# A change to a kernel

A Trainium2 kernel in raw Bass. Each change is traced through the code before it is run; then its result is given, and at the end why.

## The inputs

From the reference program:

~~~python
kernel_name = 'mk_prb_d1_jaxref_r8_18a394'
~~~

The reference program's inputs, by name, type and shape:

~~~text
L0_attn_x: float32 [8, 512, 128]
L0_attn_c_attn_w: float32 [384, 128]
L0_attn_c_attn_b: float32 [384]
L0_attn_q2l_w: float32 [32, 8]
L0_attn_q2l_b: float32 [32]
L0_attn_kv2l_w: float32 [32, 8]
L0_attn_kv2l_b: float32 [32]
L0_attn_l2o_w: float32 [8, 32]
L0_attn_l2o_b: float32 [8]
L0_attn_wqk_w: float32 [32, 32]
L0_attn_wqk_b: float32 [32]
L0_attn_cproj_w: float32 [128, 128]
L0_attn_cproj_b: float32 [128]
L0_ffn_router_w: float32 [7, 128]
L0_ffn_routing_bias: float32 [7]
L0_ffn_sw1: float32 [352, 128]
L0_ffn_sw2: float32 [128, 352]
L0_ffn_sw3: float32 [352, 128]
L0_ffn_ew1: float32 [7, 352, 128]
L0_ffn_ew2: float32 [7, 128, 352]
L0_ffn_ew3: float32 [7, 352, 128]
~~~

## The kernel

This version passes the check below. Parts that the changes do not touch are left out, as marked.

~~~python
import numpy as np
import concourse.bass as bass
from concourse import mybir
from contextlib import ExitStack
F32 = mybir.dt.float32
F32R = mybir.dt.float32r
BF16 = mybir.dt.bfloat16
I32 = mybir.dt.int32
U32 = mybir.dt.uint32
ALU = mybir.AluOpType
ACT = mybir.ActivationFunctionType
AX = mybir.AxisListType
B, T, C = 8, 512, 128
H = 16
HD = C // H
L = 32
I = 352
E = 7
P = 128
N = B * T
NT = N // P
HG = P // L
G_PER_PAIR = H // HG
PAIRS = B // 2
PT = 2 * T
QT = T // P
STEPS = PAIRS * H
GROUPS = STEPS // HG
SLOTS = 8
KROWS = 3 * L
SROWS = KROWS + 2
VW = HD + 1
PW = [T, T, T // 2, P]
POFF = [0, T, 2 * T, 2 * T + T // 2]
PCOLS = sum(PW)
IC = [P, P, I - 2 * P]
PA_USES, PB_USES = 5, 6
ETILES = NT + E - 1
ETABLE = ETILES + 2
MASKED = -3.0e38
SCALE = float(L) ** -0.5
CONSTS = ["ident", "mask", "cosr", "sinr", "sumsel", "tri", "ones", "rank", "thresh", "tileno"]
def shape_constants():
# ... lines 44 to 55 left out
    return {
        "ident": np.eye(P, dtype=np.float32),
        "mask": mask,
        "cosr": np.ascontiguousarray(np.tile(cos, (HG, 1)).astype(np.float32)),
        "sinr": np.ascontiguousarray(np.tile(sin * sign, (HG, 1)).astype(np.float32)),
# ... lines 61 to 67 left out
def build(nc, d, out):
    ctx = ExitStack()
    with ctx:
        def keep(name, shape, dt):
            return ctx.enter_context(nc.sbuf_tensor(name, shape, dt))
        def sem(name):
            return ctx.enter_context(nc.semaphore(name))
        bank = [ctx.enter_context(nc.psum_tensor(f"bank{i}", [P, 512], F32)) for i in range(8)]
        xn_rows = nc.dram_tensor("xn_rows", [N, C], F32, kind="Internal").ap()
        sorted_x = nc.dram_tensor("sorted_x", [ETABLE * P, C], F32, kind="Internal").ap()
        sorted_y = nc.dram_tensor("sorted_y", [ETILES * P, C], F32, kind="Internal").ap()
        mixed = nc.dram_tensor("mixed", [N, C], F32, kind="Internal").ap()
        ident = keep("ident_sb", [P, P], F32)
        xnT = keep("xnT", [C, N], F32)
        pos = keep("pos", [P, NT], U32)
        w_shared = keep("w_shared", [P, NT], F32)
        w_expert = keep("w_expert", [P, NT], F32)
        tile_expert = keep("tile_expert", [P, ETABLE], I32)
        attn_stack = ExitStack()
        with attn_stack:
            def sb(name, shape, dt):
                return attn_stack.enter_context(nc.sbuf_tensor(name, shape, dt))
# ... lines 90 to 107 left out
def prologue(nc, d, bank, sem, ident, xnT, pos, w_shared, w_expert, tile_expert, wf, biases, wqk, wqk_b, wvT, wout,
             const_row, cosr, sinr, mask, sumsel, xn_rows, sorted_x):
    tmp = ExitStack()
    with tmp:
        def sb(name, shape, dt):
            return tmp.enter_context(nc.sbuf_tensor(name, shape, dt))
# ... lines 114 to 145 left out
        before = sb("before", [P, E], F32)
# ... lines 147 to 182 left out
        XB = NT // 4
        X3 = d["x"].rearrange("(t p) c -> p t c", p=P)
        FOLD = [(wqk_nat[:], d["wqk_nat"]), (spread[:], d["spread"])]
        REST = [(kvT[:], d["kvT"]), (oproj[:], d["oproj"]), (bqkv[:], d["bqkv"]), (lat_b[:], d["lat_b"]),
# ... lines 187 to 191 left out
        with nc.Block() as block:
            @block.sync
            def _(sp):
                sp.dma_start(ident[:], d["ident"]).then_inc(first_in, 16)
                for i in range(4):
                    sp.dma_start(x[:, XB * i:XB * (i + 1), :], X3[:, XB * i:XB * (i + 1), :]).then_inc(x_in[i], 16)
                for dst, src in REST[4:]:
                    sp.dma_start(dst, src).then_inc(rest_in, 16)
                sp.wait_ge(xn_ready, NT)
                sp.dma_start(xn_rows.rearrange("(t p) c -> p t c", p=P), x[:]).then_inc(xn_stored, 16)
                sp.wait_ge(xn_stored, 16)
                sp.wait_ge(zero_rows, 16 * (ETABLE // 4))
            @block.gpsimd
            def _(pool):
                nc.gpsimd.memset(zeros[:], 0.0).then_inc(zeros_set, 1)
                pool.wait_ge(zeros_set, 1)
                for i in range(ETABLE // 4):
                    pool.dma_start(sorted_x[4 * P * i:4 * P * (i + 1), :].rearrange("(p a) c -> p (a c)", p=P),
                                   zeros[:]).then_inc(zero_rows, 16)
            @block.scalar
            def _(act):
                for dst, src in FOLD:
                    act.dma_start(dst, src).then_inc(fold_in, 16)
                for dst, src in REST[:4]:
                    act.dma_start(dst, src).then_inc(rest_in, 16)
                for k in range(4):
                    act.wait_ge(fold_ready, k + 1)
                    nc.scalar.copy(wf[:, k, 0, :], bank[4 + k][:]).then_inc(fold_high, 1)
                act.wait_ge(norm_step, 2)
                nc.scalar.activation(sd[:], sd[:], ACT.Sqrt).then_inc(sd_ready, 1)
                for i in range(NT // 4):
                    act.wait_ge(xt_ready, 4 * i + 4)
                    nc.scalar.copy(xnT[:, 512 * i:512 * (i + 1)], bank[i % 2][:]).then_inc(xt_copied, 1)
                act.wait_ge(l_clipped, 1)
                nc.scalar.activation(pr[:], lg[:], ACT.Exp, scale=-1.0).then_inc(neg_exp, 1)
            @block.tensor
            def _(pe):
                pe.wait_ge(fold_in, 32)
                for k in range(4):
                    nc.tensor.matmul(bank[4 + k][:], wqk_nat[:, k // 2, :], spread[:, k, :],
                                     start=True, stop=True).then_inc(fold_ready, 1)
                pe.wait_ge(rest_in, 16 * len(REST))
                for k in range(5):
                    for g in range(G_PER_PAIR):
                        at = k * G_PER_PAIR + g
                        kind, col = (k, k // 2) if k < 4 else (2, 2)
                        last = nc.tensor.matmul(bank[3][:, at:at + 1], spread[:, kind, P * g:P * (g + 1)],
                                                bqkv[:, col:col + 1], start=True, stop=True)
                last.then_inc(bias_ready, 1)
                for g in range(G_PER_PAIR):
                    last = nc.tensor.matmul(bank[2][:, 0:C], oproj[:, g, :], kvT[:, g, :],
                                            start=(g == 0), stop=(g == G_PER_PAIR - 1))
                last.then_inc(m1_ready, 1)
                pe.wait_ge(vec, 2)
                for g in range(G_PER_PAIR):
                    at = 4 * G_PER_PAIR + g
                    last = nc.tensor.matmul(bank[2][:, C:C + 1], oproj[:, g, :], biases[:, at:at + 1],
                                            start=(g == 0), stop=(g == G_PER_PAIR - 1))
                last.then_inc(o_ready, 1)
                pe.wait_ge(o_spread, 2)
                nc.tensor.matmul(bank[2][:, 2 * C:3 * C], m1T[:], cprojT[:], start=True, stop=True)
                nc.tensor.matmul(bank[2][:, 3 * C:4 * C], o_rep[:], cprojT[:], start=True,
                                 stop=True).then_inc(wout_ready, 1)
                pe.wait_ge(first_in, 16)
                for t in range(NT):
                    pe.wait_ge(xn_ready, t + 1)
                    if t % 4 == 0 and t >= 8:
                        pe.wait_ge(xt_copied, t // 4 - 1)
                    nc.tensor.transpose(bank[t // 4 % 2][:, P * (t % 4):P * (t % 4 + 1)], x[:, t, :],
                                        ident[:]).then_inc(xt_ready, 1)
                pe.wait_ge(bias_used, 1)
                for t in range(NT):
                    pe.wait_ge(xt_copied, t // 4 + 1)
                    last = nc.tensor.matmul(bank[3][:, E * t:E * (t + 1)], xnT[:, P * t:P * (t + 1)], routerT[:],
                                            start=True, stop=True)
                last.then_inc(logits_ready, 1)
                pe.wait_ge(onehot_ready, 1)
                pe.wait_ge(fold_low, 4)
                nc.tensor.matmul(bank[4][:, 0:E * NT], tri[:], oh[:].rearrange("p e t -> p (e t)"),
                                 start=True, stop=True)
                nc.tensor.matmul(bank[5][:, 0:E * NT], ones[:], oh[:].rearrange("p e t -> p (e t)"),
                                 start=True, stop=True).then_inc(prefix_ready, 1)
# ... lines 274 to 276 left out
                def chain(ins):
                    chained[0] += 1
                    ins.then_inc(vec, 1)
                    dve.wait_ge(vec, chained[0])
# ... lines 281 to 358 left out
def attention(nc, d, bank, sem, sb, ident, xnT, pos, xH, xL, wf, biases, wqk, wqk_b, wvT, wout, const_row, cosr,
# ... lines 360 to 381 left out
    S = bank[0:2]
    ST = bank[2:4]
    Y, PA, PB, M = bank[4], bank[5], bank[6], bank[7]
# ... lines 385 to 396 left out
    y_copied, z_ready, rz_ready, z_used = sem("y_copied"), sem("z_ready"), sem("rz_ready"), sem("z_used")
# ... lines 398 to 401 left out
    FIRST, LAST = -2 * HG - 2, STEPS + 5
    def chunk(n):
        G = n // HG + 2
        return (G, n % HG) if 0 <= G < GROUPS and n >= -2 * HG else (None, None)
    def split_pair(n):
        return (n + 10) // H if (n + 10) % H == 0 and (n + 10) // H < PAIRS else None
    def out_part(n):
        pair, part = n // H - 1, n % H - 1
        return (pair, part) if 0 <= pair < PAIRS and 0 <= part < 4 else (None, None)
    with nc.Block() as block:
        @block.sync
        def _(sp):
            for n in range(FIRST, LAST):
                m = n + HG
                if 0 <= m < STEPS:
                    G, h, slot = m // HG, m % HG, m % SLOTS
                    if h == 0:
                        sp.wait_ge(kh_ready, G + 1)
                        sp.wait_ge(kl_ready, G + 1)
                        sp.wait_ge(qh_ready, 2 * G + 2)
                        sp.wait_ge(pa_used, PA_USES * G + 5)
                        sp.wait_ge(pb_used, PB_USES * G + 6)
                    if m == 0:
                        sp.wait_ge(set_up, 4)
                    if m >= SLOTS:
                        sp.wait_ge(st_ready, 8 * (m - SLOTS) + 8)
                    rows = slice(L * h, L * h + L)
                    for r, (kd, qd) in enumerate(((dKH, dQH), (dKL, dQH), (dKH, dQL))):
                        sp.dma_start(Kst[L * r:L * r + L, slot, :].bitcast(F32), kd[rows, G % 2, :].bitcast(F32)).then_inc(filled[slot], 16)
                        sp.dma_start(Qst[L * r:L * r + L, slot, :].bitcast(F32), qd[rows, G % 2, :].bitcast(F32)).then_inc(filled[slot], 16)
                if 0 <= n < NT:
                    if n >= 4:
                        sp.wait_ge(row_sorted[n % 4], 16 * (n // 4))
                    sp.dma_start(xrow[:, n % 4, :], xn_rows[P * n:P * (n + 1), :]).then_inc(row_in[n % 4], 16)
                m = n + 1
                if 0 <= m < STEPS:
                    sp.wait_ge(negT_copied, m + 1)
                    if m < 2:
                        sp.wait_ge(set_up, 4)
                    if m >= SLOTS:
                        sp.wait_ge(st_ready, 8 * (m - SLOTS) + 8)
                    sp.dma_start(Qst[KROWS:SROWS, m % SLOTS, :].bitcast(F32), nmT[:, m % 2, :].bitcast(F32)).then_inc(neg_in[m % 2], 16)
                if n % H == 7 and 0 <= n < STEPS:
                    pair = n // H
                    if pair:
                        sp.wait_ge(mixed_out, 16 * pair)
                    sp.dma_start(xres[:], d["x"][PT * pair:PT * (pair + 1), :].rearrange("(t p) c -> p t c", p=P)
                                 ).then_inc(xres_in, 16)
                pair, part = out_part(n)
                if part == 3:
                    sp.wait_ge(o_added, 2 * pair + 2)
                    sp.dma_start(mixed[PT * pair:PT * (pair + 1), :].rearrange("(t p) c -> p t c", p=P),
                                 xres[:]).then_inc(mixed_out, 16)
            sp.wait_ge(mixed_out, 16 * PAIRS)
            for i in range(4):
                sp.wait_ge(row_sorted[i], 16 * (NT // 4))
        @block.gpsimd
        def _(pool):
            nc.gpsimd.memset(Kst[KROWS:P, :, :].bitcast(F32), 1.0).then_inc(set_up, 1)
            pool.wait_ge(set_up, 1)
            nc.gpsimd.memset(v[:, :, :, :, HD:VW], 1.0).then_inc(set_up, 1)
            for par in range(2):
                nc.gpsimd.memset(prob[:, par, :, POFF[1]:POFF[1] + P], 0.0).then_inc(set_up, 1)
            for n in range(FIRST, LAST):
                pair = split_pair(n)
                if pair is not None:
                    pool.wait_ge(xh_ready, pair + 1)
                    nc.gpsimd.tensor_tensor(xL[:], xnT[:, PT * pair:PT * (pair + 1)], xH[:].bitcast(F32),
                                            ALU.subtract).then_inc(xl_ready, 1)
                G, part = chunk(n)
                if part == 1:
                    pool.wait_ge(pa_used, PA_USES * G + 2)
                    pool.wait_ge(pb_used, PB_USES * G + 2)
                    nc.gpsimd.tensor_tensor(tk1[:], tk1[:], t2[:], ALU.add).then_inc(k_roped, 1)
                if part == 2:
                    pool.wait_ge(pa_used, PA_USES * G + 4)
                    pool.wait_ge(pb_used, PB_USES * G + 4)
                    nc.gpsimd.tensor_tensor(tq1[:], tq1[:], t2[:], ALU.add).then_inc(q_roped, 1)
                if part == 3:
                    pool.wait_ge(kh_ready, G + 1)
                    nc.gpsimd.tensor_tensor(dKL[:, G % 2, :], tk1[:], dKH[:, G % 2, :].bitcast(F32),
                                            ALU.subtract).then_inc(kl_ready, 1)
                if n % H == 11 and 0 <= n < STEPS:
                    pair = n // H
                    pool.wait_ge(xres_in, 16 * (pair + 1))
                    nc.gpsimd.tensor_tensor(xres[:], xres[:], const_row[:].unsqueeze(1).to_broadcast([P, 2 * QT, C]),
                                            ALU.add).then_inc(xres_const, 1)
                if 0 <= n < STEPS:
                    for j in range(QT):
                        pool.wait_ge(exp_done, 8 * n + 2 * j + 2)
                        at = POFF[j] + (P if j == 1 else 0)
                        diag = prob[:, n % 2, :, at:at + P]
                        nc.gpsimd.affine_select(out=diag, in_=diag, compare_op=ALU.is_ge, fill=0.0, base=0,
                                                pattern=[[0, 2], [1, P]], channel_multiplier=-1
                                                ).then_inc(cut_done, 1)
                if 0 <= n < NT:
                    pool.wait_ge(row_in[n % 4], 16 * (n // 4 + 1))
                    pool.indirect_dma_start(sorted_x, bass.IndirectOffsetOnAxis(pos[:, n:n + 1], 0),
                                            xrow[:, n % 4, :], None).then_inc(row_sorted[n % 4], 16)
# ... lines 501 to 554 left out
        def _(pe):
            issued = {"neg": 0, "z": 0, "yt": 0, "o": 0}
            def m_free():
                for key, s in (("neg", negT_copied), ("z", z_used), ("yt", ynT_copied), ("o", o_added)):
                    if issued[key]:
                        pe.wait_ge(s, issued[key])
            def pv(m, j):
# ... lines 562 to 576 left out
                if j == QT - 1:
                    last.then_inc(pv_done, 1)
            def project(G, part, piece):
                g = G % G_PER_PAIR
# ... lines 581 to 592 left out
                nc.tensor.matmul(bk[:], wf[:, kd, 1, cols], xH[:, xs], start=False, stop=False)
                nc.tensor.matmul(bk[:], wf[:, kd, 0, cols], xL[:, xs], start=False, stop=True).then_inc(rdy, 1)
            for n in range(FIRST, LAST):
                G, part = chunk(n)
                for i in range(8):
                    if 0 <= n + 2 < STEPS:
# ... lines 599 to 606 left out
                        nc.tensor.matmul(S[i % 2][:, 0:w],
                                         Qst[0:KROWS, m % SLOTS, T * b + P * q:T * b + P * (q + 1)],
                                         Kst[0:KROWS, m % SLOTS, T * b:T * b + w],
                                         start=True, stop=True).then_inc(s_ready, 1)
                    if 0 <= n < STEPS:
                        k = 8 * n + i
# ... lines 613 to 618 left out
                        nc.tensor.matmul(ST[i % 2][:, 0:T - q0],
                                         Kst[0:SROWS, n % SLOTS, T * b + P * j:T * b + P * (j + 1)],
                                         Qst[0:SROWS, n % SLOTS, T * b + q0:T * (b + 1)],
                                         start=True, stop=True).then_inc(st_ready, 1)
                    if 0 <= n - 1 < STEPS:
                        if i in (0, 1, 2):
# ... lines 625 to 636 left out
                    if part == 2 and i == 4:
                        pe.wait_ge(pb_used, PB_USES * G + 4)
                        for t in range(2 * QT):
                            tok = PT * (G // G_PER_PAIR) + P * t
                            g = G % G_PER_PAIR
                            last = nc.tensor.matmul(PB[:, HG * HD * t:HG * HD * (t + 1)], xnT[:, tok:tok + P],
                                                    wvT[:, HG * HD * g:HG * HD * (g + 1)], start=True, stop=True,
                                                    skip_group_check=True)
                        last.then_inc(pb_ready, 1)
                    if part == 3 and i in (4, 5):
                        f = i - 4
# ... lines 648 to 652 left out
                        nc.tensor.matmul((PA, PB)[f][:], wqk[:], tq1[:, T * f:T * (f + 1)], start=True,
                                         stop=True).then_inc((pa_ready, pb_ready)[f], 1)
                if 0 <= n - 1 < STEPS:
                    pe.wait_ge(y_copied, n)
                    m_free()
                    for q in range(QT):
                        last = nc.tensor.matmul(M[:, 2 * VW * q:2 * VW * (q + 1)], ysb[:, P * q:P * (q + 1)],
                                                sumsel[:], start=True, stop=True, skip_group_check=True)
                    last.then_inc(z_ready, 1)
                    issued["z"] += 1
                pair, part = out_part(n)
                if part in (0, 2):
                    m_free()
                    for t in range(QT):
                        last = nc.tensor.transpose(M[:, P * t:P * (t + 1)], yn[:, pair % 2, 2 * part + t, :],
                                                   ident[:])
                    last.then_inc(ynT_ready, 1)
                    issued["yt"] += 1
                if part in (1, 3):
                    m_free()
                    for t in range(QT):
                        last = nc.tensor.matmul(M[:, C * t:C * (t + 1)], yT[:, P * t:P * (t + 1)], wout[:],
                                                start=True, stop=True, skip_group_check=True)
                    last.then_inc(o_ready2, 1)
                    issued["o"] += 1
        @block.vector
        def _(dve):
# ... lines 680 to 704 left out
            for n in range(FIRST, LAST):
# ... lines 706 to 744 left out
                if 0 <= n - 1 < STEPS:
                    m = n - 1
                    Z = M[:, 0:2 * VW * QT].rearrange("p (q b c) -> p q b c", q=QT, b=2)
# ... lines 748 to 754 left out
                    nc.vector.tensor_tensor(o, Z[:, :, :, 0:HD], rz[:].unsqueeze(3).to_broadcast([P, QT, 2, HD]),
                                            ALU.mult).then_inc(z_used, 1)
                pair, part = out_part(n)
                if part in (1, 3):
                    dve.wait_ge(o_ready2, 2 * pair + part // 2 + 1)
                    dve.wait_ge(xres_const, pair + 1)
                    half = xres[:, 2 * (part - 1):2 * (part - 1) + QT, :].rearrange("p t c -> p (t c)")
                    nc.vector.tensor_tensor(half, half, M[:], ALU.add).then_inc(o_added, 1)
def experts(nc, d, bank, sem, ident, xnT, pos, w_shared, w_expert, tile_expert, sorted_x, sorted_y, mixed, out):
    tmp = ExitStack()
    with tmp:
        def sb(name, shape, dt):
            return tmp.enter_context(nc.sbuf_tensor(name, shape, dt))
        w13 = sb("w13", [C, (E + 1), 2 * I], F32)
        w2 = sb("w2", [P, (E + 1), 3, C], F32)
        xs = sb("xs", [P, 4, C], F32)
        xsT = sb("xsT", [C, 2, P], F32)
        g1 = sb("g1", [P, 2, I], F32)
        gg = sb("gg", [P, 2, I], F32)
        gT = sb("gT", [P, 2, 3, P], F32)
        ye = sb("ye", [P, 4, C], F32)
        h1 = sb("h1", [P, 2, 512], F32)
        hT = sb("hT", [P, 2, 3, 512], F32)
        acc = sb("acc", [P, NT, C], F32)
        yg = sb("yg", [P, NT, C], F32)
        w_in = sem("w_in")
        shared_in = sem("shared_in")
        xs_in = [sem(f"xs_in{i}") for i in range(4)]
        xsT_ready, xsT_copied = sem("xsT_ready"), sem("xsT_copied")
        h_ready, silu_done, gate_done = sem("h_ready"), sem("silu_done"), sem("gate_done")
        gT_ready, gT_copied, y_ready, y_copied = (sem("gT_ready"), sem("gT_copied"), sem("ye_ready"),
                                                  sem("ye_copied"))
        y_out = [sem(f"y_out{i}") for i in range(4)]
        acc_in = sem("acc_in")
        gathered = sem("gathered")
        sh_ready, sh_silu, sh_gate = sem("sh_ready"), sem("sh_silu"), sem("sh_gate")
        so_ready, so_added, e_added, out_done = sem("so_ready"), sem("so_added"), sem("e_added"), sem("out_done")
        XT, GT, YB = bank[6], bank[7], bank[4:6]
        xs_rows = sorted_x.rearrange("(t p) c -> t p c", p=P)
        sy_rows = sorted_y.rearrange("(t p) c -> t p c", p=P)
        with nc.Block() as block:
            @block.sync
            def _(sp):
                sp.dma_start(w13[:, 0:E, :], d["w13"][:, 0:E, :]).then_inc(w_in, 16)
                sp.dma_start(w2[:, 0:E, :, :], d["w2"][:, 0:E, :, :]).then_inc(w_in, 16)
                for t in range(ETILES + 1):
                    if t >= 4:
                        sp.wait_ge(xsT_ready, t - 3)
                    sp.dma_start(xs[:, t % 4, :], xs_rows[t]).then_inc(xs_in[t % 4], 16)
                    if t == 4:
                        sp.dma_start(w13[:, E, :], d["w13"][:, E, :]).then_inc(shared_in, 16)
                        sp.dma_start(w2[:, E, :, :], d["w2"][:, E, :, :]).then_inc(shared_in, 16)
                        sp.dma_start(acc[:], mixed.rearrange("(t p) c -> p t c", p=P)).then_inc(acc_in, 16)
                    if t >= 2:
                        u = t - 2
                        sp.wait_ge(y_copied, u + 1)
                        sp.dma_start(sy_rows[u], ye[:, u % 4, :]).then_inc(y_out[u % 4], 16)
                u = ETILES - 1
                sp.wait_ge(y_copied, u + 1)
                sp.dma_start(sy_rows[u], ye[:, u % 4, :]).then_inc(y_out[u % 4], 16)
                for c in range(N // 512):
                    sp.wait_ge(e_added, c + 1)
                    sp.dma_start(out[512 * c:512 * (c + 1), :].rearrange("(t p) c -> p t c", p=P),
                                 acc[:, 4 * c:4 * (c + 1), :]).then_inc(out_done, 16)
                sp.wait_ge(out_done, 16 * (N // 512))
            @block.gpsimd
            def _(pool):
                for i in range(4):
                    pool.wait_ge(y_out[i], 16 * len(range(i, ETILES, 4)))
                for t in range(NT):
                    pool.indirect_dma_start(yg[:, t, :], None, sorted_y,
                                            bass.IndirectOffsetOnAxis(pos[:, t:t + 1], 0)).then_inc(gathered, 16)
                    if t % 4 == 3:
                        pool.wait_ge(gathered, 16 * (t + 1))
            @block.scalar
            def _(act):
                for t in range(ETILES + 1):
                    act.wait_ge(xsT_ready, t + 1)
                    if t >= 2:
                        act.wait_ge(h_ready, t - 1)
                    nc.scalar.copy(xsT[:, t % 2, :], XT[:, P * (t % 2):P * (t % 2 + 1)]).then_inc(xsT_copied, 1)
                    if t:
                        u = t - 1
                        act.wait_ge(h_ready, u + 1)
                        if u >= 2:
                            act.wait_ge(gate_done, u - 1)
                        nc.scalar.activation(g1[:, u % 2, :], bank[2 * (u % 2)][:, 0:I], ACT.Silu
                                             ).then_inc(silu_done, 1)
                        act.wait_ge(y_ready, u + 1)
                        if u >= 4:
                            act.wait_ge(y_out[u % 4], 16 * (u // 4))
                        nc.scalar.copy(ye[:, u % 4, :], YB[u % 2][:, 0:C]).then_inc(y_copied, 1)
                for c in range(N // 512):
                    for k in range(3):
                        u = 3 * c + k
                        act.wait_ge(sh_ready, u + 1)
                        if u >= 2:
                            act.wait_ge(sh_gate, u - 1)
                        nc.scalar.activation(h1[0:IC[k], u % 2, :], bank[2 * (u % 2)][0:IC[k], :], ACT.Silu
                                             ).then_inc(sh_silu, 1)
            @block.tensor
            def _(pe):
                pe.wait_ge(w_in, 32)
                for t in range(ETILES + 2):
                    if t <= ETILES:
                        pe.wait_ge(xs_in[t % 4], 16 * (t // 4 + 1))
                        if t >= 1:
                            pe.wait_ge(xsT_copied, t)
                        nc.tensor.transpose(XT[:, P * (t % 2):P * (t % 2 + 1)], xs[:, t % 4, :], ident[:]
                                            ).then_inc(xsT_ready, 1)
                    if 1 <= t <= ETILES:
                        u = t - 1
                        e = pe.value_load(tile_expert[0:1, u:u + 1], min_val=0, max_val=E - 1)
                        if u >= 2:
                            pe.wait_ge(gate_done, u - 1)
                        nc.tensor.matmul(bank[2 * (u % 2)][:, 0:I], xsT[:, u % 2, :], w13[:, bass.ds(e, 1), 0:I],
                                         start=True, stop=True)
                        nc.tensor.matmul(bank[2 * (u % 2) + 1][:, 0:I], xsT[:, u % 2, :],
                                         w13[:, bass.ds(e, 1), I:2 * I], start=True, stop=True).then_inc(h_ready, 1)
                        pe.wait_ge(gate_done, u + 1)
                        if u >= 1:
                            pe.wait_ge(gT_copied, u)
                        for k in range(3):
                            last = nc.tensor.transpose(GT[0:IC[k], P * k:P * (k + 1)],
                                                       gg[:, u % 2, P * k:P * k + IC[k]], ident[:])
                        last.then_inc(gT_ready, 1)
                        pe.wait_ge(gT_copied, u + 1)
                        if u >= 2:
                            pe.wait_ge(y_copied, u - 1)
                        for k in range(3):
                            last = nc.tensor.matmul(YB[u % 2][:, 0:C], gT[0:IC[k], u % 2, k, :],
                                                    w2[0:IC[k], bass.ds(e, 1), k, :], start=(k == 0), stop=(k == 2))
                        last.then_inc(y_ready, 1)
                pe.wait_ge(shared_in, 32)
                pe.wait_ge(y_copied, ETILES)
                for c in range(N // 512):
                    for k in range(3):
                        u = 3 * c + k
                        if u >= 2:
                            pe.wait_ge(sh_gate, u - 1)
                        for half in range(2):
                            last = nc.tensor.matmul(bank[2 * (u % 2) + half][0:IC[k], :],
                                                    w13[:, E, half * I + P * k:half * I + P * k + IC[k]],
                                                    xnT[:, 512 * c:512 * (c + 1)], start=True, stop=True)
                        last.then_inc(sh_ready, 1)
                    pe.wait_ge(sh_gate, 3 * c + 3)
                    if c >= 2:
                        pe.wait_ge(so_added, c - 1)
                    for t in range(4):
                        for k in range(3):
                            last = nc.tensor.matmul(YB[c % 2][:, C * t:C * (t + 1)],
                                                    hT[0:IC[k], c % 2, k, P * t:P * (t + 1)],
                                                    w2[0:IC[k], E, k, :], start=(k == 0), stop=(k == 2),
                                                    skip_group_check=True)
                    last.then_inc(so_ready, 1)
            @block.vector
            def _(dve):
                for t in range(ETILES):
                    dve.wait_ge(silu_done, t + 1)
                    if t >= 2:
                        dve.wait_ge(gT_ready, t - 1)
                    nc.vector.tensor_tensor(gg[:, t % 2, :], g1[:, t % 2, :], bank[2 * (t % 2) + 1][:, 0:I],
                                            ALU.mult).then_inc(gate_done, 1)
                    dve.wait_ge(gT_ready, t + 1)
                    if t >= 2:
                        dve.wait_ge(y_ready, t - 1)
                    nc.vector.tensor_copy(gT[:, t % 2, 0:2, :].rearrange("p k t -> p (k t)"), GT[:, 0:2 * P])
                    nc.vector.tensor_copy(gT[0:IC[2], t % 2, 2, :], GT[0:IC[2], 2 * P:3 * P]).then_inc(gT_copied, 1)
                dve.wait_ge(acc_in, 16)
                for c in range(N // 512):
                    for k in range(3):
                        u = 3 * c + k
                        dve.wait_ge(sh_silu, u + 1)
                        if c >= 2:
                            dve.wait_ge(so_ready, c - 1)
                        nc.vector.tensor_tensor(hT[0:IC[k], c % 2, k, :], h1[0:IC[k], u % 2, :],
                                                bank[2 * (u % 2) + 1][0:IC[k], :], ALU.mult).then_inc(sh_gate, 1)
                    dve.wait_ge(so_ready, c + 1)
                    for t in range(4):
                        tt = 4 * c + t
                        last = nc.vector.scalar_tensor_tensor(acc[:, tt, :], YB[c % 2][:, C * t:C * (t + 1)],
                                                              w_shared[:, tt:tt + 1], acc[:, tt, :], ALU.mult,
                                                              ALU.add)
                    last.then_inc(so_added, 1)
                    dve.wait_ge(so_added, c + 1)
                    dve.wait_ge(gathered, 64 * (c + 1))
                    for t in range(4):
                        tt = 4 * c + t
                        last = nc.vector.scalar_tensor_tensor(acc[:, tt, :], yg[:, tt, :], w_expert[:, tt:tt + 1],
                                                              acc[:, tt, :], ALU.mult, ALU.add)
                    last.then_inc(e_added, 1)
def block_diagonal(w):
    a, b = w.shape
    out = np.zeros((H * a, H * b), w.dtype)
    for h in range(H):
        out[h * a:(h + 1) * a, h * b:(h + 1) * b] = w
    return out
def kernel(L0_attn_x, L0_attn_c_attn_w, L0_attn_c_attn_b, L0_attn_q2l_w, L0_attn_q2l_b, L0_attn_kv2l_w,
# ... lines 953 to 968 left out
    lat_b = np.stack([np.tile(z, HG) for z in (q2lb, q2lb[swap], kv2lb, kv2lb[swap], kv2lb)
# ... lines 970 to 972 left out
    w2 = np.concatenate([a(L0_ffn_ew2), a(L0_ffn_sw2)[None]])
    w13 = np.concatenate([w1, w3], axis=1).transpose(2, 0, 1)
    w2t = np.zeros((E + 1, 3 * P, C), w2.dtype)
    w2t[:, :I] = w2.transpose(0, 2, 1)
    arrays = {
# ... lines 978 to 980 left out
        "out_b": np.tile(a(L0_attn_l2o_b), H)[:, None], "cprojT": a(L0_attn_cproj_w).T,
        "cproj_b": np.broadcast_to(a(L0_attn_cproj_b), (P, C)), "routerT": a(L0_ffn_router_w).T,
        "router_b": np.broadcast_to(a(L0_ffn_routing_bias), (P, E)), "wqk_bd": wqk_bd,
        "wqk_b": np.tile(a(L0_attn_wqk_b), HG)[:, None], "wvT": cw[2 * C:].T, "w13": w13,
# ... lines 985 to 988 left out
    d = {k[3:]: nc.dram_tensor(k, z.shape, mybir.dt.from_np(z.dtype), kind="ExternalInput").ap()
         for k, z in arrays.items()}
    out = nc.dram_tensor("out_0", (N, C), F32, kind="ExternalOutput").ap()
# ... lines 992 to 995 left out
~~~

## The check

Each version is built for the chip and then run in the instruction-level simulator with its race detector on. The run must end, and the outputs must be finite and agree with the reference within bounds. A version can fail by a data race, a semaphore race, a deadlock, NaN or inf, wrong values, a read of memory that it has not written, or a refusal by the build. The simulator fills memory that was never written with NaN and refuses most reads of bytes that still belong to an earlier tile.

## Change 1, to the kernel above

~~~diff
--- before.py
+++ after.py
@@ -35,6 +35,9 @@
 PCOLS = sum(PW)
 IC = [P, P, I - 2 * P]
 PA_USES, PB_USES = 5, 6
+TC = 512
+TT = TC // P
+CHUNKS = N // TC
 ETILES = NT + E - 1
 ETABLE = ETILES + 2
 MASKED = -3.0e38
@@ -767,60 +770,54 @@
             return tmp.enter_context(nc.sbuf_tensor(name, shape, dt))
         w13 = sb("w13", [C, (E + 1), 2 * I], F32)
         w2 = sb("w2", [P, (E + 1), 3, C], F32)
-        xs = sb("xs", [P, 4, C], F32)
+        xs = sb("xs", [P, ETABLE, C], F32)
         xsT = sb("xsT", [C, 2, P], F32)
         g1 = sb("g1", [P, 2, I], F32)
         gg = sb("gg", [P, 2, I], F32)
         gT = sb("gT", [P, 2, 3, P], F32)
-        ye = sb("ye", [P, 4, C], F32)
-        h1 = sb("h1", [P, 2, 512], F32)
-        hT = sb("hT", [P, 2, 3, 512], F32)
+        ye = sb("ye", [P, ETILES, C], F32)
+        h1 = sb("h1", [P, 2, TC], F32)
+        hT = sb("hT", [P, 2, 3, TC], F32)
         acc = sb("acc", [P, NT, C], F32)
         yg = sb("yg", [P, NT, C], F32)
-        w_in = sem("w_in")
-        shared_in = sem("shared_in")
-        xs_in = [sem(f"xs_in{i}") for i in range(4)]
+        shared_in, w_in, xs_in, acc_in = sem("shared_in"), sem("w_in"), sem("xs_in"), sem("acc_in")
         xsT_ready, xsT_copied = sem("xsT_ready"), sem("xsT_copied")
         h_ready, silu_done, gate_done = sem("h_ready"), sem("silu_done"), sem("gate_done")
         gT_ready, gT_copied, y_ready, y_copied = (sem("gT_ready"), sem("gT_copied"), sem("ye_ready"),
                                                   sem("ye_copied"))
-        y_out = [sem(f"y_out{i}") for i in range(4)]
-        acc_in = sem("acc_in")
-        gathered = sem("gathered")
+        y_out, gathered = sem("y_out"), sem("gathered")
         sh_ready, sh_silu, sh_gate = sem("sh_ready"), sem("sh_silu"), sem("sh_gate")
         so_ready, so_added, e_added, out_done = sem("so_ready"), sem("so_added"), sem("e_added"), sem("out_done")
-        XT, GT, YB = bank[6], bank[7], bank[4:6]
-        xs_rows = sorted_x.rearrange("(t p) c -> t p c", p=P)
-        sy_rows = sorted_y.rearrange("(t p) c -> t p c", p=P)
+        XT, Y, GT, SY = bank[4], bank[5], bank[6:8], bank[6:8]
+        xs_rows = sorted_x.rearrange("(t p) c -> p t c", p=P)
+        sy_rows = sorted_y.rearrange("(t p) c -> p t c", p=P)
+        WL = 4
+        XL = 5
+        XW = ETABLE // XL
         with nc.Block() as block:
             @block.sync
             def _(sp):
-                sp.dma_start(w13[:, 0:E, :], d["w13"][:, 0:E, :]).then_inc(w_in, 16)
-                sp.dma_start(w2[:, 0:E, :, :], d["w2"][:, 0:E, :, :]).then_inc(w_in, 16)
-                for t in range(ETILES + 1):
-                    if t >= 4:
-                        sp.wait_ge(xsT_ready, t - 3)
-                    sp.dma_start(xs[:, t % 4, :], xs_rows[t]).then_inc(xs_in[t % 4], 16)
-                    if t == 4:
-                        sp.dma_start(w13[:, E, :], d["w13"][:, E, :]).then_inc(shared_in, 16)
-                        sp.dma_start(w2[:, E, :, :], d["w2"][:, E, :, :]).then_inc(shared_in, 16)
-                        sp.dma_start(acc[:], mixed.rearrange("(t p) c -> p t c", p=P)).then_inc(acc_in, 16)
-                    if t >= 2:
-                        u = t - 2
-                        sp.wait_ge(y_copied, u + 1)
-                        sp.dma_start(sy_rows[u], ye[:, u % 4, :]).then_inc(y_out[u % 4], 16)
-                u = ETILES - 1
-                sp.wait_ge(y_copied, u + 1)
-                sp.dma_start(sy_rows[u], ye[:, u % 4, :]).then_inc(y_out[u % 4], 16)
-                for c in range(N // 512):
+                sp.dma_start(w13[:, E, :], d["w13"][:, E, :]).then_inc(shared_in, 16)
+                sp.dma_start(w2[:, E, :, :], d["w2"][:, E, :, :]).then_inc(shared_in, 16)
+                for i in range(XL):
+                    sp.dma_start(xs[:, XW * i:XW * (i + 1), :], xs_rows[:, XW * i:XW * (i + 1), :]
+                                 ).then_inc(xs_in, 16)
+                sp.dma_start(acc[:], mixed.rearrange("(t p) c -> p t c", p=P)).then_inc(acc_in, 16)
+                for i in range(0, E, 2):
+                    j = min(i + 2, E)
+                    sp.dma_start(w13[:, i:j, :], d["w13"][:, i:j, :]).then_inc(w_in, 16)
+                    sp.dma_start(w2[:, i:j, :, :], d["w2"][:, i:j, :, :]).then_inc(w_in, 16)
+                for t in range(1, ETILES, 2):
+                    sp.wait_ge(y_copied, t + 1)
+                    sp.dma_start(sy_rows[:, t - 1:t + 1, :], ye[:, t - 1:t + 1, :]).then_inc(y_out, 16)
+                for c in range(CHUNKS):
                     sp.wait_ge(e_added, c + 1)
-                    sp.dma_start(out[512 * c:512 * (c + 1), :].rearrange("(t p) c -> p t c", p=P),
-                                 acc[:, 4 * c:4 * (c + 1), :]).then_inc(out_done, 16)
-                sp.wait_ge(out_done, 16 * (N // 512))
+                    sp.dma_start(out[TC * c:TC * (c + 1), :].rearrange("(t p) c -> p t c", p=P),
+                                 acc[:, TT * c:TT * (c + 1), :]).then_inc(out_done, 16)
+                sp.wait_ge(out_done, 16 * CHUNKS)
             @block.gpsimd
             def _(pool):
-                for i in range(4):
-                    pool.wait_ge(y_out[i], 16 * len(range(i, ETILES, 4)))
+                pool.wait_ge(y_out, 16 * (ETILES // 2))
                 for t in range(NT):
                     pool.indirect_dma_start(yg[:, t, :], None, sorted_y,
                                             bass.IndirectOffsetOnAxis(pos[:, t:t + 1], 0)).then_inc(gathered, 16)
@@ -828,23 +825,7 @@
                         pool.wait_ge(gathered, 16 * (t + 1))
             @block.scalar
             def _(act):
-                for t in range(ETILES + 1):
-                    act.wait_ge(xsT_ready, t + 1)
-                    if t >= 2:
-                        act.wait_ge(h_ready, t - 1)
-                    nc.scalar.copy(xsT[:, t % 2, :], XT[:, P * (t % 2):P * (t % 2 + 1)]).then_inc(xsT_copied, 1)
-                    if t:
-                        u = t - 1
-                        act.wait_ge(h_ready, u + 1)
-                        if u >= 2:
-                            act.wait_ge(gate_done, u - 1)
-                        nc.scalar.activation(g1[:, u % 2, :], bank[2 * (u % 2)][:, 0:I], ACT.Silu
-                                             ).then_inc(silu_done, 1)
-                        act.wait_ge(y_ready, u + 1)
-                        if u >= 4:
-                            act.wait_ge(y_out[u % 4], 16 * (u // 4))
-                        nc.scalar.copy(ye[:, u % 4, :], YB[u % 2][:, 0:C]).then_inc(y_copied, 1)
-                for c in range(N // 512):
+                def shared_silu(c):
                     for k in range(3):
                         u = 3 * c + k
                         act.wait_ge(sh_ready, u + 1)
@@ -852,42 +833,33 @@
                             act.wait_ge(sh_gate, u - 1)
                         nc.scalar.activation(h1[0:IC[k], u % 2, :], bank[2 * (u % 2)][0:IC[k], :], ACT.Silu
                                              ).then_inc(sh_silu, 1)
+                def copy_xT(t):
+                    act.wait_ge(xsT_ready, t + 1)
+                    if t >= 2:
+                        act.wait_ge(h_ready, t - 1)
+                    nc.scalar.copy(xsT[:, t % 2, :], XT[:, P * (t % 2):P * (t % 2 + 1)]).then_inc(xsT_copied, 1)
+                for c in range(CHUNKS // 2):
+                    shared_silu(c)
+                for t in range(2):
+                    copy_xT(t)
+                for t in range(ETILES + 2):
+                    if t < ETILES:
+                        act.wait_ge(h_ready, t + 1)
+                        if t >= 2:
+                            act.wait_ge(gate_done, t - 1)
+                        nc.scalar.activation(g1[:, t % 2, :], bank[2 * (t % 2)][:, 0:I], ACT.Silu
+                                             ).then_inc(silu_done, 1)
+                    if t + 2 < ETILES:
+                        copy_xT(t + 2)
+                    if t >= 2:
+                        u = t - 2
+                        act.wait_ge(y_ready, u + 1)
+                        nc.scalar.copy(ye[:, u, :], Y[:, P * (u % 2):P * (u % 2 + 1)]).then_inc(y_copied, 1)
+                for c in range(CHUNKS // 2, CHUNKS):
+                    shared_silu(c)
             @block.tensor
             def _(pe):
-                pe.wait_ge(w_in, 32)
-                for t in range(ETILES + 2):
-                    if t <= ETILES:
-                        pe.wait_ge(xs_in[t % 4], 16 * (t // 4 + 1))
-                        if t >= 1:
-                            pe.wait_ge(xsT_copied, t)
-                        nc.tensor.transpose(XT[:, P * (t % 2):P * (t % 2 + 1)], xs[:, t % 4, :], ident[:]
-                                            ).then_inc(xsT_ready, 1)
-                    if 1 <= t <= ETILES:
-                        u = t - 1
-                        e = pe.value_load(tile_expert[0:1, u:u + 1], min_val=0, max_val=E - 1)
-                        if u >= 2:
-                            pe.wait_ge(gate_done, u - 1)
-                        nc.tensor.matmul(bank[2 * (u % 2)][:, 0:I], xsT[:, u % 2, :], w13[:, bass.ds(e, 1), 0:I],
-                                         start=True, stop=True)
-                        nc.tensor.matmul(bank[2 * (u % 2) + 1][:, 0:I], xsT[:, u % 2, :],
-                                         w13[:, bass.ds(e, 1), I:2 * I], start=True, stop=True).then_inc(h_ready, 1)
-                        pe.wait_ge(gate_done, u + 1)
-                        if u >= 1:
-                            pe.wait_ge(gT_copied, u)
-                        for k in range(3):
-                            last = nc.tensor.transpose(GT[0:IC[k], P * k:P * (k + 1)],
-                                                       gg[:, u % 2, P * k:P * k + IC[k]], ident[:])
-                        last.then_inc(gT_ready, 1)
-                        pe.wait_ge(gT_copied, u + 1)
-                        if u >= 2:
-                            pe.wait_ge(y_copied, u - 1)
-                        for k in range(3):
-                            last = nc.tensor.matmul(YB[u % 2][:, 0:C], gT[0:IC[k], u % 2, k, :],
-                                                    w2[0:IC[k], bass.ds(e, 1), k, :], start=(k == 0), stop=(k == 2))
-                        last.then_inc(y_ready, 1)
-                pe.wait_ge(shared_in, 32)
-                pe.wait_ge(y_copied, ETILES)
-                for c in range(N // 512):
+                def shared_hidden(c):
                     for k in range(3):
                         u = 3 * c + k
                         if u >= 2:
@@ -895,33 +867,82 @@
                         for half in range(2):
                             last = nc.tensor.matmul(bank[2 * (u % 2) + half][0:IC[k], :],
                                                     w13[:, E, half * I + P * k:half * I + P * k + IC[k]],
-                                                    xnT[:, 512 * c:512 * (c + 1)], start=True, stop=True)
+                                                    xnT[:, TC * c:TC * (c + 1)], start=True, stop=True)
                         last.then_inc(sh_ready, 1)
+                def shared_out(c):
                     pe.wait_ge(sh_gate, 3 * c + 3)
                     if c >= 2:
                         pe.wait_ge(so_added, c - 1)
-                    for t in range(4):
+                    for t in range(TT):
                         for k in range(3):
-                            last = nc.tensor.matmul(YB[c % 2][:, C * t:C * (t + 1)],
+                            last = nc.tensor.matmul(SY[c % 2][:, C * t:C * (t + 1)],
                                                     hT[0:IC[k], c % 2, k, P * t:P * (t + 1)],
                                                     w2[0:IC[k], E, k, :], start=(k == 0), stop=(k == 2),
                                                     skip_group_check=True)
                     last.then_inc(so_ready, 1)
+                def x_transpose(t):
+                    pe.wait_ge(xs_in, 16 * XL)
+                    if t >= 1:
+                        pe.wait_ge(xsT_copied, t)
+                    nc.tensor.transpose(XT[:, P * (t % 2):P * (t % 2 + 1)], xs[:, t, :], ident[:]
+                                        ).then_inc(xsT_ready, 1)
+                pe.wait_ge(shared_in, 32)
+                half_chunks = CHUNKS // 2
+                for c in range(half_chunks):
+                    shared_hidden(c)
+                    if c:
+                        shared_out(c - 1)
+                x_transpose(0)
+                x_transpose(1)
+                shared_out(half_chunks - 1)
+                pe.wait_ge(w_in, 16 * 2 * WL)
+                e_of = {}
+                for t in range(ETILES + 2):
+                    if t < ETILES:
+                        e = pe.value_load(tile_expert[0:1, t:t + 1], min_val=0, max_val=E - 1)
+                        e_of[t] = e
+                        pe.wait_ge(xsT_copied, t + 1)
+                        if t >= 2:
+                            pe.wait_ge(gate_done, t - 1)
+                        else:
+                            pe.wait_ge(sh_gate, 3 * half_chunks)
+                        nc.tensor.matmul(bank[2 * (t % 2)][:, 0:I], xsT[:, t % 2, :], w13[:, bass.ds(e, 1), 0:I],
+                                         start=True, stop=True)
+                        nc.tensor.matmul(bank[2 * (t % 2) + 1][:, 0:I], xsT[:, t % 2, :],
+                                         w13[:, bass.ds(e, 1), I:2 * I], start=True, stop=True).then_inc(h_ready, 1)
+                    if t + 2 < ETILES:
+                        x_transpose(t + 2)
+                    if 1 <= t <= ETILES:
+                        u = t - 1
+                        pe.wait_ge(gate_done, u + 1)
+                        if u >= 2:
+                            pe.wait_ge(gT_copied, u - 1)
+                        else:
+                            pe.wait_ge(so_added, half_chunks - 1 + u)
+                        for k in range(3):
+                            last = nc.tensor.transpose(GT[u % 2][0:IC[k], P * k:P * (k + 1)],
+                                                       gg[:, u % 2, P * k:P * k + IC[k]], ident[:])
+                        last.then_inc(gT_ready, 1)
+                    if t >= 2:
+                        u = t - 2
+                        pe.wait_ge(gT_copied, u + 1)
+                        if u >= 1:
+                            pe.wait_ge(y_copied, u)
+                        for k in range(3):
+                            last = nc.tensor.matmul(Y[:, P * (u % 2):P * (u % 2 + 1)], gT[0:IC[k], u % 2, k, :],
+                                                    w2[0:IC[k], bass.ds(e_of[u], 1), k, :], start=(k == 0),
+                                                    stop=(k == 2), skip_group_check=True)
+                        last.then_inc(y_ready, 1)
+                pe.wait_ge(gate_done, ETILES)
+                pe.wait_ge(gT_copied, ETILES)
+                for c in range(half_chunks, CHUNKS):
+                    shared_hidden(c)
+                    if c > half_chunks:
+                        shared_out(c - 1)
+                shared_out(CHUNKS - 1)
             @block.vector
             def _(dve):
-                for t in range(ETILES):
-                    dve.wait_ge(silu_done, t + 1)
-                    if t >= 2:
-                        dve.wait_ge(gT_ready, t - 1)
-                    nc.vector.tensor_tensor(gg[:, t % 2, :], g1[:, t % 2, :], bank[2 * (t % 2) + 1][:, 0:I],
-                                            ALU.mult).then_inc(gate_done, 1)
-                    dve.wait_ge(gT_ready, t + 1)
-                    if t >= 2:
-                        dve.wait_ge(y_ready, t - 1)
-                    nc.vector.tensor_copy(gT[:, t % 2, 0:2, :].rearrange("p k t -> p (k t)"), GT[:, 0:2 * P])
-                    nc.vector.tensor_copy(gT[0:IC[2], t % 2, 2, :], GT[0:IC[2], 2 * P:3 * P]).then_inc(gT_copied, 1)
-                dve.wait_ge(acc_in, 16)
-                for c in range(N // 512):
+                def shared_gate(c):
                     for k in range(3):
                         u = 3 * c + k
                         dve.wait_ge(sh_silu, u + 1)
@@ -929,20 +950,51 @@
                             dve.wait_ge(so_ready, c - 1)
                         nc.vector.tensor_tensor(hT[0:IC[k], c % 2, k, :], h1[0:IC[k], u % 2, :],
                                                 bank[2 * (u % 2) + 1][0:IC[k], :], ALU.mult).then_inc(sh_gate, 1)
+                def shared_add(c):
                     dve.wait_ge(so_ready, c + 1)
-                    for t in range(4):
-                        tt = 4 * c + t
-                        last = nc.vector.scalar_tensor_tensor(acc[:, tt, :], YB[c % 2][:, C * t:C * (t + 1)],
-                                                              w_shared[:, tt:tt + 1], acc[:, tt, :], ALU.mult,
-                                                              ALU.add)
+                    for t in range(TT * c, TT * (c + 1)):
+                        last = nc.vector.scalar_tensor_tensor(acc[:, t, :], SY[c % 2][:, C * (t % TT):C * (t % TT + 1)],
+                                                              w_shared[:, t:t + 1], acc[:, t, :], ALU.mult, ALU.add)
                     last.then_inc(so_added, 1)
+                def expert_add(c):
                     dve.wait_ge(so_added, c + 1)
-                    dve.wait_ge(gathered, 64 * (c + 1))
-                    for t in range(4):
-                        tt = 4 * c + t
-                        last = nc.vector.scalar_tensor_tensor(acc[:, tt, :], yg[:, tt, :], w_expert[:, tt:tt + 1],
-                                                              acc[:, tt, :], ALU.mult, ALU.add)
+                    dve.wait_ge(gathered, 16 * TT * (c + 1))
+                    for t in range(TT * c, TT * (c + 1)):
+                        last = nc.vector.scalar_tensor_tensor(acc[:, t, :], yg[:, t, :], w_expert[:, t:t + 1],
+                                                              acc[:, t, :], ALU.mult, ALU.add)
                     last.then_inc(e_added, 1)
+                half_chunks = CHUNKS // 2
+                for c in range(half_chunks):
+                    shared_gate(c)
+                    if c == 1:
+                        dve.wait_ge(acc_in, 16)
+                    if c:
+                        shared_add(c - 1)
+                shared_add(half_chunks - 1)
+                for t in range(ETILES + 1):
+                    if t < ETILES:
+                        dve.wait_ge(silu_done, t + 1)
+                        if t >= 2:
+                            dve.wait_ge(gT_ready, t - 1)
+                        nc.vector.tensor_tensor(gg[:, t % 2, :], g1[:, t % 2, :], bank[2 * (t % 2) + 1][:, 0:I],
+                                                ALU.mult).then_inc(gate_done, 1)
+                    if t:
+                        u = t - 1
+                        dve.wait_ge(gT_ready, u + 1)
+                        if u >= 2:
+                            dve.wait_ge(y_ready, u - 1)
+                        nc.vector.tensor_copy(gT[:, u % 2, 0:2, :].rearrange("p k t -> p (k t)"),
+                                              GT[u % 2][:, 0:2 * P])
+                        nc.vector.tensor_copy(gT[0:IC[2], u % 2, 2, :], GT[u % 2][0:IC[2], 2 * P:3 * P]
+                                              ).then_inc(gT_copied, 1)
+                for c in range(half_chunks, CHUNKS):
+                    shared_gate(c)
+                    if c > half_chunks:
+                        shared_add(c - 1)
+                        expert_add(c - half_chunks - 1)
+                shared_add(CHUNKS - 1)
+                for c in range(half_chunks - 1, CHUNKS):
+                    expert_add(c)
 def block_diagonal(w):
     a, b = w.shape
     out = np.zeros((H * a, H * b), w.dtype)
~~~

### Trace

1. The diff in order.
- Constants: `TC = 512`, `TT = 4`, `CHUNKS = 4096 // 512 = 8`.
- Buffers: `xs` goes from 4 to `ETABLE = 40` slots, `ye` from 4 to `ETILES = 38`; `h1` and `hT` keep their size.
- Semaphores: `xs_in` and `y_out` become one each; `w_in` and `shared_in` get new counts.
- Banks: `XT` = 4, `Y` = 5 (both slots), `GT` = 6, 7, `SY` = 6, 7; 0 to 3 stay the hidden banks.
- SP: loads come up front; `sorted_y` is stored two tiles at a time. Pool: one wait on `y_out`.
- ACT, PE, DVE: shared chunks 0..3, then 38 expert tiles software-pipelined, then shared chunks 4..7. `e_of` keeps the expert registers.

2. Space. w13 22528, w2 12288, xs 20480, xsT 1024, g1 2816, gg 2816, gT 3072, ye 19456, h1 4096, hT 12288, acc 16384, yg 16384: 133632 bytes. The kept tensors printed in `build` add 512 + 16384 + 128 + 128 + 128 + 160 = 17440. That is 151072, well below the usable 208 KiB, provided the attention buffers are released; that call is left out and unchanged.

3. Loads on SP. `XW = 40 // 5 = 8`, so five DMAs cover tiles 0..39. Are rows of tile 39 written? `zero_rows` runs `ETABLE // 4 = 10` DMAs of 512 rows, 5120 = 40·128, and SP waits for all of them in the prologue. `xs_in` ends at 80 and the only wait is `16 * XL` = 80. `range(0, E, 2)` gives 0, 2, 4, 6: eight DMAs, 128, and `16 * 2 * WL` = 128. `shared_in` is 32 against 32. Could a shared DMA semaphore be met by a mixture? The Trainium skill warns that one semaphore for several DMAs in flight is ambiguous at partial counts. Every wait here asks for the whole total.

4. Stores. `t` = 1, 3, .., 37 is 19 DMAs, each after `y_copied >= t + 1`, each with its own `ye` slots. Pool waits 16·19 = 304, the total, so all 38 tiles of `sorted_y` have landed before the gathers. `gathered` is waited by Pool after every four gathers, so 64(c+1) cannot be met by later ones.

5. Shared chunks 0..3. PE: hidden(0), hidden(1), out(0), hidden(2), out(1), hidden(3), out(2), transposes 0 and 1, out(3). DVE: gate(0), gate(1), `acc_in`, add(0), gate(2), add(1), gate(3), add(2), add(3). Does hidden(2) at u = 8 need a gate that DVE withholds? It needs `sh_gate >= 7`, the first piece of gate(2). DVE reaches that after add(0), and out(0) is issued before hidden(2). The same holds for u = 11 with add(1) and out(1). `hT` slot 0 is rewritten by gate(2) after `so_ready >= 1`. Hidden banks at u wait for gate u-2, which follows the SiLU of u-2. `SY[0]` for out(2) waits `so_added >= 1`. `acc` is first read in add(0), after `acc_in`.

6. Entry to the transposes. x_transpose(1) needs `xsT_copied >= 1`, from ACT after shared_silu(3). That needs `sh_gate >= 10`, the first piece of gate(3), whose `so_ready >= 2` is met by out(1). No cycle with out(3), which follows. On bank 4, transpose t waits for copies 0..t-1, so ACT reading one half and PE writing the other never overlap.

7. Expert t = 0, 1. The hidden banks were last used at u = 10 (banks 0, 1) and u = 11 (2, 3); `sh_gate >= 12` covers both. `xsT_copied >= t + 1` gives the input. `GT[0]` is bank 6, last read by add(2): `so_added >= half_chunks - 1 + 0` = 3. `GT[1]` is bank 7, last read by add(3): 4. Both are exact, and DVE finishes add(3) before its expert loop.

8. Middle trip t = 10 on PE.
- h(10) waits `gate_done >= 9`, tile 8, the last user of banks 0, 1.
- x_transpose(12) waits `xsT_copied >= 12`. copy_xT(11) is in ACT trip 9 and needs `xsT_ready >= 12` (PE trip 9) and `h_ready >= 10` (tile 9).
- GT(9) waits `gate_done >= 10` and `gT_copied >= 8`, the copy of tile 7 out of the same bank.
- Y(8) waits `gT_copied >= 9`, DVE trip 9, and `y_copied >= 8`, tile 7 in ACT trip 9, whose `y_ready >= 8` came from PE trip 9.

All needs point to earlier PE trips or to work already issued above in the same trip. DVE trip 10: gate waits `silu_done >= 11`, `gT_ready >= 9` (gg of tile 8 consumed); the copy of tile 9 waits `gT_ready >= 10` and `y_ready >= 8` (gT of tile 7 consumed). `g1` waits `gate_done >= t - 1`; `xsT` slot reuse waits `h_ready >= t - 1`.

9. Bank 5 holds both Y slots. PE writes tile u only after `y_copied >= u`, so no ACT read is in flight. `start=True` clears written-bits over the bank, but only one accumulation group is open at a time and the earlier slot has been copied.

10. Last trips. PE t = 38 does GT(37), Y(36); t = 39 does Y(37). DVE t = 38 copies tile 37. ACT t = 38, 39 copies 36, 37. Counts reach 38 everywhere, and no transpose past tile 37 is issued or awaited.

11. Chunks 4..7. PE waits `gate_done >= 38` and `gT_copied >= 38`, freeing banks 0..3 and 6, 7. Hidden u = 12 needs `sh_gate >= 11`, already met. out(4) needs `sh_gate >= 15`, `so_added >= 3`. gate(4) needs `so_ready >= 3`. DVE runs expert_add(0), (1), (2) inside trips 5, 6, 7, then 3..7: eight in order, so `e_added` counts match SP's output chunks. expert_add(0) waits for gathers that depend only on Y work already issued. Read-after-write on `acc` is closed by `dve.wait_ge(so_added, c + 1)`.

12. `e_of`. A value loaded at t is used again at t + 2. Would a later load overwrite it? The old code also made 38 loads, each bound to its own result. `value_load` returns a value, and the printed code shows no shared register being rewritten. The dict keeps 38 Python values alive; whether that pressures a register pool depends on the builder, which the Trainium skill does not describe. No fault is established here.

13. New semaphore names `xs_in`, `y_out` could meet an attention semaphore only in unseen lines; those printed do not use them. Operands are legal: ACT and DVE read PSUM, PE writes fp32 there, and Pool touches only DRAM and SBUF.

14. Nothing found fails. The riskiest new access is the transpose into `GT[u % 2]` over banks just used by `SY`, closed by `pe.wait_ge(so_added, half_chunks - 1 + u)`. The residual doubt is the longer register lifetime. The forecast is that the version passes.

Verdict before the run: it passes the check (chance of passing: 85 in 100).

### Result

The version passed the check.

## Why change 1 passed

A near version failed with a data race:

~~~text
PsumBankConflict: PSUM bank conflict (core 0): Activation READ(bank4) and the earlier PE WRITE(bank4) both use PSUM bank 4, partitions 0-31, and nothing orders them: the earlier instruction is PE instruction #2626 and engine Activation is only synchronized with PE instructions through #2625.
Prior Instruction I-11825 :  PE Matmult wait:S[xs_in]>=80 out=[dt.float32@bank4_set+128:[[512, 128], [1, 128]]] in=[dt.float32@ident_sb_set:[[128, 128], [1, 128]], dt.float32@xs_set+128:[[5120, 128], [1, 128]]] start_tensor_calc=True stop_tensor_calc=True is_transpose=True tile_size=(128, 128) tile_position=(0, 0)  update:S[xsT_ready]++1
[cut]
~~~

From that version to this one:

~~~diff
--- before.py
+++ after.py
@@ -883,6 +883,6 @@
                 def x_transpose(t):
                     pe.wait_ge(xs_in, 16 * XL)
-                    if t >= 2:
-                        pe.wait_ge(xsT_copied, t - 1)
+                    if t >= 1:
+                        pe.wait_ge(xsT_copied, t)
                     nc.tensor.transpose(XT[:, P * (t % 2):P * (t % 2 + 1)], xs[:, t, :], ident[:]
                                         ).then_inc(xsT_ready, 1)
@@ -927,6 +927,6 @@
                         u = t - 2
                         pe.wait_ge(gT_copied, u + 1)
-                        if u >= 2:
-                            pe.wait_ge(y_copied, u - 1)
+                        if u >= 1:
+                            pe.wait_ge(y_copied, u)
                         for k in range(3):
                             last = nc.tensor.matmul(Y[:, P * (u % 2):P * (u % 2 + 1)], gT[0:IC[k], u % 2, k, :],
~~~

The easiest place to break is a PSUM bank holding two alternating halves. `XT` (`bank[4]`) and now `Y` (`bank[5]`) each carry both parities, so rotating halves does not separate the engines. The message reports a conflict per bank and partition range, and the Trainium skill's PSUM page says the same: disjoint columns of one bank and quadrant still collide.

In `x_transpose`, `pe.wait_ge(xsT_copied, t)` makes transpose t wait until tile t-1 has been copied out. The near version had `xsT_copied, t - 1` from t = 2, as if each half were private. Its message names the PE transpose writing `bank4_set+128` from `xs_set+128`, which is tile 1; the ACT side is likely `copy_xT(0)`, since ACT is synchronized with PE only through the preceding instruction.

`Y` has the same shape. The kernel before the change put tiles in two banks through `YB = bank[4:6]`, so `y_copied, u - 1` was right there. With both slots in `bank[5]`, `pe.wait_ge(y_copied, u)` is needed. The near run stopped on bank 4, so the bank 5 fault is not run, and likely. The rotations of `GT` and `SY` do use separate banks, and `so_added` guards the handover.

On a chip. No chip run of this version is shown, and a pass in the simulator leaves that open.

The trace in hindsight. The forecast was right. Steps 6 and 9 decided it: they check bank 4 and bank 5 as whole banks, not halves, which is what the near version got wrong. Step 1 is false in one phrase: "`w_in` and `shared_in` get new counts"; `shared_in` is waited at 32 before and after, and only `w_in` moves, from 32 to 128. Step 14 ranks the `GT` handover riskiest; the near run shows the bank 4 halves were where it broke. Step 12 left the lifetime of 38 loaded values open as builder behaviour; the build accepted it. Step 2 rested on the left-out release of the attention buffers, and the pass agrees with it.

To carry over. When a change places two alternating slots in one PSUM bank and quadrant, and the writer and the reader are different engines, check that the writer waits for the previous slot's reader, not the one two back; where nothing else orders them, a wait of two back suits only slots in separate banks or quadrants.
